# A change to a kernel

A Trainium2 kernel in raw Bass. Each change is traced through the code before it is run; then its result is given, and at the end why.

## The inputs

From the reference program:

~~~python
kernel_name = 'mk_xattn_ffn_d1_seqx_r8_465f9f'
~~~

The reference program's inputs, by name, type and shape:

~~~text
x: float32 [32, 64, 512]
ctx_4096: float32 [32, 64, 512]
L0_xattn_Wq: float32 [512, 4096]
L0_xattn_bq: float32 [4096]
L0_xattn_Wkv: float32 [512, 2048]
L0_xattn_bkv: float32 [2048]
L0_xattn_Wo: float32 [4096, 512]
L0_xattn_bo: float32 [512]
L0_ffn_router_w: float32 [8, 512]
L0_ffn_router_b: float32 [8]
L0_ffn_A: float32 [8, 16, 512]
L0_ffn_Bm: float32 [8, 512, 16]
~~~

## The kernel

This version passes the check below. Parts that the changes do not touch are left out, as marked.

~~~python
from contextlib import ExitStack
from itertools import count
import concourse.bass as bass
import concourse.mybir as mybir
F32 = mybir.dt.float32
F32R = mybir.dt.float32r
ACT = mybir.ActivationFunctionType
ALU = mybir.AluOpType
AX = mybir.AxisListType.X
P = 128
B, L, D = 32, 64, 512
NH, NKV, HD = 32, 8, 128
G = NH // NKV
KC = D // P
TOK = B * L
TILES = TOK // P
UTOK = 512
UNITS = TOK // UTOK
NU = NKV * UNITS
DUOS = UNITS // 2
ND = NU // 2
UB = UTOK // L
PAIRS = UB // 2
QR = 32
# ... lines 25 to 27 left out
CHUNKS = 2 * NKV // KVH // 2
PARTS = 2
PTILES = TILES // PARTS
STEPS = PARTS * CHUNKS
E, R = 8, 16
ER = E * R
FN = ER + E
ETILES = 8
EBATCHES = TILES // ETILES
# ... lines 37 to 40 left out
SLOTS = 3
LN_STEPS = 10
RING = 4
XBUFS = 4
OPS = 7
DUO_TASKS = 2 * OPS + 2 * UT
# ... lines 47 to 50 left out
BUF_OF = {0: 0, 1: 1, 2: 2, 3: 3, 5: 0, 4: 2, 6: 1}
# ... lines 52 to 63 left out
TENSOR_TAIL = parse(
# ... lines 65 to 74 left out
def start_order():
# ... lines 76 to 78 left out
    for j in range(STEPS):
        part, chunk = j // CHUNKS, j % CHUNKS
        for t in range(PTILES):
# ... lines 82 to 88 left out
            if j == STEPS - 1:
# ... lines 90 to 99 left out
    after = {("V", 0, 1): [("S", 8)], ("V", 0, 5): [("S", 12)], ("V", 0, 6): [("n", 8), ("n", 12)],
             ("V", 1, 3): [("n", 10), ("n", 14)],
             ("V", 2, 5): [("S", 0)], ("K", 2, 0, 0): [("S", 4)], ("K", 2, 1, 3): [("n", 0), ("n", 4)]}
# ... lines 103 to 110 left out
def build(nc, x, ctx_in, wq, bq, wkv, bkv, wo, bo, router_w, router_b, A, Bm, out, keys_dram, values_dram):
    ctx = ExitStack()
    with ctx:
# ... lines 114 to 124 left out
        x_dram = nc.dram_tensor("x_dram", (DUOS, OPS, P, 2 * D * 2), F32, kind="Internal").ap()
# ... lines 126 to 130 left out
        y = sb("y", [P, TILES, D])
        c_stage, bias_rows = y[:, 0:PTILES, :], y[0:NH + NKV, PTILES, 0:HD]
        w_h, w_l = sb("w_h", [P, OPS, 2, HALF], F32R), sb("w_l", [P, OPS, 2, HALF], F32R)
# ... lines 134 to 138 left out
        xo = sb("xo", [P, OPS, 2, 2, D], F32R)
        qT_h, qT_l = sb("qT_h", [P, 2, UB, G, L], F32R), sb("qT_l", [P, 2, UB, G, L], F32R)
        oT_h, oT_l = (xo[:, 4 + i].rearrange("p s k n -> p (s k) n") for i in range(2))
        pT_h, pT_l = (xo[:, 6, i].rearrange("p k n -> p (k n)").rearrange("p (n q) -> p n q", n=PAIRS)
                      for i in range(2))
        cT = [tuple(q[:, i].rearrange("p b h l -> p (b h l)").rearrange("p (c n) -> p c n", c=KC) for q in (qT_h, qT_l))
              for i in range(2)]
        (fw_h, bm_h), (fw_l, bm_l) = (
            (m[:, 0:KC * FN].rearrange("p (c n) -> p c n", c=KC), m[:, KC * FN:KC * FN + D])
            for m in (q.rearrange("p u b h l -> p (u b h l)") for q in (qT_h, qT_l)))
        k_raw = sb("k_raw", [P, UB, L])
        kT = sb("kT", [P, UB, 2, L], F32R)
        v_raw = sb("v_raw", [P, PAIRS, HD])
        v_h, v_l = sb("v_h", [P, PAIRS, HD], F32R), sb("v_l", [P, PAIRS, HD], F32R)
# ... lines 153 to 159 stand in the diff
        lg, lg2, sel1, sel2, mark = (
            parts[:, 2, i * ETILES * E:(i + 1) * ETILES * E].rearrange("p (t e) -> p t e", e=E) for i in range(5))
        m1, m2, top, diff, gate1, gate2 = (
            parts[:, 2, 5 * ETILES * E + i * ETILES:5 * ETILES * E + (i + 1) * ETILES] for i in range(6))
        low_or_x = sb("low_or_x", [P, 2 * D])
        half = low_or_x.rearrange("p (c n q) -> p c n q", c=2, q=G * L)
        s = low_or_x.rearrange("p (n l) -> p n l", l=QR)
        xn = low_or_x.rearrange("p (t d) -> p t d", d=D)
        xn_tail = (k_raw.rearrange("p b l -> p (b l)"), raw[:, KC - 1, :])
        row_max, row_sum, other = (sb(name, [P, 2 * D // QR]) for name in ("row_max", "row_sum", "other"))
        stats = sb("stats", [P, TILES, 6])
        mean, apart = sb("mean", [P, TILES]), sb("apart", [P, 4])
        rstd = sb("rstd", [P, TILES])
# ... lines 173 to 180 left out
        w_loaded, wo_loaded, k_loaded, v_loaded = sem("w_loaded"), sem("wo_loaded"), sem("k_loaded"), sem("v_loaded")
        x_loaded = [sem(f"x_loaded{t}") for t in range(TILES)]
        c_loaded = [sem(f"c_loaded{t}") for t in range(PTILES)]
        kv_stored = [sem(f"kv_stored{t}") for t in range(SLOTS)]
        blocks_stored, out_stored = sem("blocks_stored"), sem("out_stored")
        block_loaded = [sem(f"block_loaded{b}") for b in range(XBUFS)]
# ... lines 187 to 189 left out
        small_high, x_high, q_high, k_high = sem("small_high"), sem("x_high"), sem("q_high"), sem("k_high")
# ... lines 191 to 196 left out
        ring_emptied, tile_emptied = sem("ring_emptied"), sem("tile_emptied")
# ... lines 198 to 204 left out
        k_low, v_low, resid_ready, rstd_ready = sem("k_low"), sem("v_low"), sem("resid_ready"), sem("rstd_ready")
        p_low, q_low, diff_ready, diff_low = sem("p_low"), sem("q_low"), sem("diff_ready"), sem("diff_low")
        START = start_order()
# ... lines 208 to 221 left out
        QLOWS = STEPS * KC
        tile_no = {name: n for n, name in enumerate(name for name in START + TENSOR_TAIL if name[0] in ("c", "x", "f"))}
        norm_order = [name for name in START + TENSOR_TAIL if name[0] in ("x", "f")]
        norm_no = {name: n for n, name in enumerate(norm_order)}
        batches = [("x", t) for t in (8, 12, 0, 4)] + [("f", t) for t in range(0, TILES, 4)]
        DUO_TILES = [(8 + i, 12 + i) for i in range(4)] + [(i, 4 + i) for i in range(4)]
        kv_order = [name for name in START if name[0] in "KV"]
        kv_no = {name: m for m, name in enumerate(kv_order)}
        kv_value = []
        for m, name in enumerate(kv_order):
            kv_value.append((kv_value[m - SLOTS] if m >= SLOTS else 0) + (32 if name[0] == "V" else 16))
# ... lines 233 to 238 left out
        def f_tile(t):
            if t < 8:
                two = (xo[:, t // 2, 0, t % 2, :], xo[:, t // 2, 1, t % 2, :])
            elif t < 8 + OPS:
# ... lines 243 to 246 left out
        def block_cols(t, op, part):
            return xo[:, op, part, :, t % 4 * P:(t % 4 + 1) * P]
        def tile_bank(name):
            n = tile_no[name]
# ... lines 251 to 283 left out
        def _(sp):
            def load_w(step, src, col):
                if not isinstance(step, int) or step > 0:
                    sp.wait_ge(wo_low, step * KC)
                sp.dma_start(raw[:], src[:, :, bass.ds(col, D)]).then_inc(w_loaded, 16)
            def load_wo(src, w_done):
                sp.wait_ge(w_low, w_done)
                sp.dma_start(raw[:], src).then_inc(wo_loaded, 16)
            def load_c(t):
                if t >= PTILES:
                    sp.wait_ge(tile_filled, tile_no["c", t - PTILES] + 1)
                sp.dma_start(c_stage[:, t % PTILES, :], c_rows[t * P:(t + 1) * P, :]).then_inc(c_loaded[t % PTILES], 16)
            def load_x(t):
                sp.dma_start(y[:, t, :], x_rows[t * P:(t + 1) * P, :]).then_inc(x_loaded[t], 16)
            def store_kv(name):
                m = kv_no[name]
                sp.wait_ge(ring_emptied, pos[name] + 1)
                part, chunk = name[1] // CHUNKS, name[1] % CHUNKS
                if name[0] == "V":
                    for i in range(2):
                        sp.dma_start(values_v[:, chunk * KVH:(chunk + 1) * KVH, 2 * (part * PTILES + name[2]) + i, :],
                                     kv_stage[i * L:(i + 1) * L, m % SLOTS, :].rearrange("p (g d) -> p g d", d=HD)
                                     ).then_inc(kv_stored[m % SLOTS], 16)
                else:
                    r0, c0 = (chunk * KVH + name[3]) * HD, (part * (PTILES // 4) + name[2]) * UTOK
# ... lines 309 to 319 stand in the diff
            sp.dma_start(bias_rows[0:NH, :], bq.rearrange("(h p) -> h p", p=HD)).then_inc(bias_loaded, 16)
            sp.dma_start(bias_rows[NH:NH + NKV, :], bkv[0:NKV * HD].rearrange("(h p) -> h p", p=HD)).then_inc(bias_loaded, 16)
            sp.dma_start(bv_bc, bkv[NKV * HD:2 * NKV * HD].rearrange("(a d) -> a d", a=1).broadcast_to([P, NKV * HD])
                         ).then_inc(bias_loaded, 16)
            for t in range(4, 8):
                load_c(t)
            for t in range(9, 12):
                load_x(t)
            sp.dma_start(bo_bc, bo.rearrange("(a d) -> a d", a=1).broadcast_to([P, D])).then_inc(bc_loaded, 16)
            sp.dma_start(rb_bc[:], router_b.rearrange("(a d) -> a d", a=1).broadcast_to([P, E])).then_inc(bc_loaded, 16)
            for name in START:
                if name[0] in "KV":
                    if name[0] == "V" and name[2] == 0:
                        load_wo(wkv_v[:, :, name[1] % CHUNKS * D:(name[1] % CHUNKS + 1) * D], name[1] * KC + KC)
                    if name == ("V", 0, 0):
                        sp.wait_ge(ring_filled, pos["bias",] + 1)
                        for t in (8, 12, 13, 14, 15):
                            load_x(t)
                    store_kv(name)
                    if name[0] == "K" and name[2:] == (0, 1):
                        if name[1] + 1 < STEPS:
# ... lines 341 to 350 stand in the diff
                        for t in range(PTILES + 4, TILES):
                            load_c(t)
                if name in (("K", 1, 1, 3), ("V", 2, 4)):
                    last = 11 if name[0] == "K" else 15
                    sp.wait_ge(tile_filled, tile_no["c", last] + 1)
                    for t in range(last - 11, last - 7):
                        load_x(t)
# ... lines 358 to 362 left out
            def load_keys(g, T, u):
                if not isinstance(u, int) or u > 0:
                    sp.wait_ge(k_low, u)
                sp.dma_start(k_raw.rearrange("p b l -> p (b l)"), keys_at(g, T)).then_inc(k_loaded, 16)
            def load_values(g, T, u):
                if not isinstance(u, int) or u > 0:
                    sp.wait_ge(v_low, u)
                for i in range(2):
                    sp.dma_start(v_raw[i * L:(i + 1) * L], values_at(g, T, i)).then_inc(v_loaded, 16)
            def load_block(p, op, used):
                sp.wait_ge(prod_filled, used)
                sp.dma_start(xo[:, BUF_OF[op]].rearrange("p s k n -> p (s k n)").bitcast(F32), x_dram[p, op]
                             ).then_inc(block_loaded[BUF_OF[op]], 16)
            def duo(g, p, first):
                d = g * DUOS + p
                last_group = isinstance(g, int) and g == NKV - 1
                last = last_group and p == DUOS - 1
# ... lines 380 to 397 stand in the diff
                    sp.dma_start(router_rows, router_w).then_inc(small_loaded, 16)
                    for c in range(KC):
                        sp.dma_start(bm_rows.rearrange("p (c e r) -> p c e r", c=KC, e=E)[:, c],
# ... lines 401 to 415 stand in the diff
            duo(0, 0, True)
            duo(0, 1, False)
            with sp.Fori(1, NKV - 1) as g:
                duo(g, 0, False)
                duo(g, 1, False)
            duo(NKV - 1, 0, False)
            duo(NKV - 1, 1, False)
            load_values(NKV - 1, UNITS - 1, NU - 1)
            for t in range(TILES):
                sp.wait_ge(ring_emptied, pos["e", t] + 1)
                sp.dma_start(out_rows[t * P:(t + 1) * P, :], y[:, t, :]).then_inc(out_stored, 16)
            sp.wait_ge(out_stored, 16 * TILES)
        @block.gpsimd
        def _(pool):
# ... lines 430 to 434 left out
            for e in range(E):
                last = nc.gpsimd.memset(rev[:, e:e + 1], float(E - e))
            last.then_inc(const_ready, 1)
# ... lines 438 to 448 left out
            def split_q(g, ops, first):
                for op in ops:
                    pool.wait_ge(w_high, QLOWS + g * OPS + USE_OF[op] + 1)
# ... lines 452 to 471 left out
            def keys_low(u):
                pool.wait_ge(k_high, u + 1)
                low(kT[:, :, 1, :], k_raw[:], kT[:, :, 0, :]).then_inc(k_low, 1)
            def values_low(u):
                pool.wait_ge(v_high, u + 1)
                low(v_l[:], v_raw[:], v_h[:]).then_inc(v_low, 1)
# ... lines 478 to 481 left out
            def differences(i):
                t = DUO_TILES[i][0]
# ... lines 484 to 487 left out
                low(xo[:, 2:6, 1, :, t % 4 * P:(t % 4 + 1) * P], t_mem,
                    xo[:, 2:6, 0, :, t % 4 * P:(t % 4 + 1) * P]).then_inc(diff_low, 1)
            def residual(t):
                pool.wait_ge(xn_ready, norm_no["x", t] + 1)
                nc.gpsimd.tensor_tensor(y[:, t, :], y[:, t, :], bo_bc, ALU.add).then_inc(resid_ready, 1)
            def duo(g, p, first):
                d = g * DUOS + p
                last_group = isinstance(g, int) and g == NKV - 1
                split = p == 1 and not last_group
                if p == 1:
                    split_wo(STEPS + g, [0, 1])
                keys_low(2 * d)
                if not first:
                    shift(2 * d - 1, 1)
                query_low(d, "c11", 0)
                if p == 1:
                    split_wo(STEPS + g, [2])
                if not first:
                    normalise(2 * d - 1, 0)
# ... lines 507 to 512 stand in the diff
                query_low(d, "c21", 1)
                if not first:
                    normalise(2 * d - 1, 1)
                    probs_low(2 * d - 1, 0)
                    probs_low(2 * d - 1, 1)
                query_low(d, "c22", 0)
                query_low(d, "c12", 0)
# ... lines 520 to 547 left out
            for t in (8, 12, 9, 13):
                residual(t)
# ... lines 550 to 553 left out
            for t in (10, 14, 11, 15):
                residual(t)
            split_wo(2, range(KC))
            root("x", 0)
            root("x", 4)
            split_wv(3)
            differences(4)
            split_wo(3, range(KC))
# ... lines 562 to 568 stand in the diff
            with pool.Fori(1, NKV - 1) as g:
                duo(g, 0, False)
                duo(g, 1, False)
            duo(NKV - 1, 0, False)
            duo(NKV - 1, 1, False)
            normalise(NU - 1, 0)
            values_low(NU - 1)
            probs_low(NU - 1, 0)
# ... lines 577 to 580 left out
            root("f", TILES - 8)
            root("f", TILES - 4)
        @block.scalar
        def _(act):
# ... lines 585 to 596 left out
            def split_q(g, ops, first):
                for op in ops:
                    if op in COMBOS:
                        act.wait_ge(combined, g * 4 + COMBOS[op])
                    else:
                        act.wait_ge(w_loaded, (STEPS + g) * 16 + 16)
                    high(w_h[:, op], w_source(op, first)).then_inc(w_high, 1)
            def tile_high(name):
                n, kind, t = tile_no[name], name[0], name[1]
# ... lines 606 to 610 left out
                i = [n for n, two in enumerate(DUO_TILES) if t in two][0]
                cols = slice(t % 4 * P, (t % 4 + 1) * P)
                if t == DUO_TILES[i][0]:
                    if i > 0:
                        act.wait_ge(diff_ready, i)
                    act.copy(x_copy, src)
                    if i == 4:
                        act.wait_ge(blocks_stored, 16 * OPS)
                    high(xo[:, 0:2, 0, :, cols], src.rearrange("p (o k) n -> p o k n", o=2)).then_inc(x_high, 1)
                else:
# ... lines 621 to 626 stand in the diff
                    act.wait_ge(q_low, d * 8)
                act.copy(slot_of("x", r), ring[:, product_slot(p, 1, r), :]).then_inc(copied, 1)
            def query_high(d, c, r):
                act.wait_ge(summed, d * len(SUMS) + SUM_AT[c, r])
                high(q_place(qT_h, c, r), slot_of(c, r).rearrange("p (b l) -> p b l", l=L)).then_inc(q_high, 1)
            def keys_high(u):
                act.wait_ge(k_loaded, u * 16 + 16)
                high(kT[:, :, 0, :], k_raw[:]).then_inc(k_high, 1)
# ... lines 635 to 637 left out
            def values_high(u):
                act.wait_ge(v_loaded, u * 32 + 32)
                high(v_h[:], v_raw[:]).then_inc(v_high, 1)
            def output_high(u, c, i):
                act.wait_ge(o_filled, u * 4 + 2 * c + i + 1)
                if i == 0 and (not isinstance(u, int) or u > 0):
# ... lines 644 to 646 left out
            def swap(dst, src, blocks):
                for q in (0, 2):
                    act.copy(dst[q * QR:(q + 1) * QR, blocks], src[(q + 1) * QR:(q + 2) * QR, blocks])
                    last = act.copy(dst[(q + 1) * QR:(q + 2) * QR, blocks], src[q * QR:(q + 1) * QR, blocks])
                return last
            def copy_half(u, c):
                act.wait_ge(scores_filled, u * 4 + 2 * c + 2)
                act.copy(half[L:P, c], att_s[L:P, :, 0, :])
                act.copy(half[0:L, c], att_s[0:L, :, 1, :]).then_inc(half_copied, 1)
# ... lines 656 to 658 left out
            def exponents(u, c):
                blocks = slice(c * D // QR, (c + 1) * D // QR)
                act.wait_ge(shifted, u * 2 + c + 1)
                nc.scalar.activation(s[:, blocks, :], s[:, blocks, :], ACT.Exp, scale=ATT_SCALE).then_inc(exp_done, 1)
            def swap_sum(u, c):
                act.wait_ge(sum_done, u * 2 + c + 1)
                swap(other, row_sum, slice(c * D // QR, (c + 1) * D // QR)).then_inc(sum_swapped, 1)
            def duo(g, p, first):
# ... lines 667 to 672 stand in the diff
                            act.wait_ge(out_filled, 2 * d * UT - 2 * UT)
                        split_wo(STEPS + g, [c])
                if first:
# ... lines 676 to 684 stand in the diff
                if not first:
                    swap_max(2 * d - 1, 1)
                wo_high_part(2)
                if not first:
                    output_high(2 * d - 2, 0, 0)
                    output_high(2 * d - 2, 0, 1)
                query_high(d, "c11", 0)
                if not first:
# ... lines 693 to 704 left out
                query_high(d, "c22", 0)
                if not first:
                    probs_high(2 * d - 1, 0)
                copy_half(2 * d, 0)
                if split:
                    split_q(g + 1, [0], False)
                if not first:
                    probs_high(2 * d - 1, 1)
# ... lines 713 to 718 stand in the diff
                    output_high(2 * d - 1, 0, 0)
# ... lines 720 to 731 stand in the diff
                swap_sum(2 * d, 1)
                probs_high(2 * d, 0)
                copy_half(2 * d + 1, 0)
# ... lines 735 to 741 stand in the diff
                n = pos.get(name)
                if name[0] in "cx":
                    tile_high(name)
                elif name[0] == "bias":
                    split_wv(0)
                elif name[0] == "V" and name[2] == 2:
                    if name[1] > 0:
                        act.wait_ge(ring_filled, pos["K", name[1] - 1, 1, KVH - 1] + 1)
                    split_wo(name[1], range(KC))
                elif name[0] == "K" and name[2:] == (0, 0):
# ... lines 752 to 758 stand in the diff
                duo(g, 0, False)
                duo(g, 1, False)
            duo(NKV - 1, 0, False)
            duo(NKV - 1, 1, False)
            for name in SCALAR_TAIL:
                kind, n = name[0], pos.get(name)
                if kind == "half":
                    copy_half(NU - 1, 1)
# ... lines 767 to 798 left out
        def _(dve):
            def low(dst, src, high_part):
                return nc.vector.tensor_tensor(dst, src, high_part.bitcast(F32), ALU.subtract)
            def tile_low(name):
                n, kind, t = tile_no[name], name[0], name[1]
                src = tile_bank(name).rearrange("p (c n) -> p c n", c=KC)
                if kind != "x":
                    hi, lo = (c_tile if kind == "c" else f_tile)(t)
                    dve.wait_ge(x_high, n + 1)
                    low(lo, src, hi).then_inc(tile_emptied, 1)
                    return
                i = [n for n, two in enumerate(DUO_TILES) if t in two][0]
                cols = slice(t % 4 * P, (t % 4 + 1) * P)
                dve.wait_ge(x_high, n + 1)
                if t == DUO_TILES[i][0]:
                    low(xo[:, 0:2, 1, :, cols], src.rearrange("p (o k) n -> p o k n", o=2),
                        xo[:, 0:2, 0, :, cols]).then_inc(tile_emptied, 1)
                else:
                    if i > 0:
                        dve.wait_ge(diff_low, i)
# ... lines 819 to 821 left out
                    low(xo[:, 6, 1, :, cols], src[:, 2:4, :], xo[:, 6, 0, :, cols]).then_inc(tile_emptied, 1)
            def keys_or_values(name):
# ... lines 824 to 826 left out
                if m >= SLOTS:
                    dve.wait_ge(kv_stored[m % SLOTS], kv_value[m - SLOTS])
                dve.wait_ge(ring_filled, n + 1)
                chunk = name[1] % CHUNKS
                if name[0] == "V":
                    ins = nc.vector.tensor_tensor(kv_stage[:, m % SLOTS, :], ring[:, n % RING, :],
                                                  bv_bc[:, chunk * D:(chunk + 1) * D], ALU.add)
                else:
                    head = NH + chunk * KVH + name[3]
                    ins = nc.vector.tensor_scalar(kv_stage[:, m % SLOTS, :], ring[:, n % RING, :], bias[:, head:head + 1],
                                                  None, ALU.add)
                ins.then_inc(ring_emptied, 1)
            def combine_w(g, what, first):
                s2, s1, s3, s4 = w_combos(first)
                if what == 1:
                    dve.wait_ge(w_loaded, (STEPS + g) * 16 + 16)
                    if first:
                        dve.wait_ge(diff_low, 8)
                        dve.wait_ge(tile_filled, tile_no["x", 7] + 1)
# ... lines 846 to 883 left out
            def ln_tile(kind, t):
# ... lines 885 to 887 left out
                if n >= 2:
                    dve.wait_ge(tile_filled, tile_no[norm_order[n - 2]] + 1)
                if kind == "f" and t < 2:
                    dve.wait_ge((k_low, wo_low)[t], (NU, (STEPS + NKV) * KC)[t])
# ... lines 892 to 899 left out
            def slot_free(d, name, r):
                if not isinstance(d, int) or d > 0:
                    dve.wait_ge(q_low, d * 8 - 8 + LOW_AT[name, r])
            def y_sum(d, p, r):
                dve.wait_ge(copied, d * 2 + r + 1)
                slot_free(d, "c12", r)
                nc.vector.tensor_tensor(slot_of("y", r), product_of(d, p, 6, r), slot_of("x", r), ALU.add).then_inc(summed, 1)
            def z_sum(g, d, p, r):
                slot_free(d, "c22", r)
                if p == 0 and r == 1:
                    dve.wait_ge(w_low, QLOWS + g * OPS + OPS)
# ... lines 911 to 924 left out
            def s_add(u, c):
                cols = slice(c * D, (c + 1) * D)
                dve.wait_ge(half_copied, u * 2 + c + 1)
                if not isinstance(u, int) or u > 0:
                    dve.wait_ge(p_low, u * 2 - 1 + c)
                whole = sT[:, cols].rearrange("p (n q) -> p n q", n=2)
                nc.vector.tensor_tensor(whole[0:L], att_s[0:L, :, 0, :], half[L:P, c], ALU.add)
                nc.vector.tensor_tensor(whole[L:P], att_s[L:P, :, 1, :], half[0:L, c], ALU.add).then_inc(s_added, 1)
            def s_max(u, c):
                cols, blocks = slice(c * D, (c + 1) * D), slice(c * D // QR, (c + 1) * D // QR)
                dve.wait_ge(s_added, u * 2 + c + 1)
                nc.vector.transpose(low_or_x[:, cols], sT[:, cols]).then_inc(s_turned, 1)
                dve.wait_ge(s_turned, u * 2 + c + 1)
                nc.vector.tensor_reduce(row_max[:, blocks], s[:, blocks, :], AX, ALU.max).then_inc(max_done, 1)
            def s_peak(u, c):
                blocks = slice(c * D // QR, (c + 1) * D // QR)
                dve.wait_ge(max_swapped, u * 2 + c + 1)
                nc.vector.tensor_tensor(row_max[:, blocks], row_max[:, blocks], other[:, blocks],
                                        ALU.max).then_inc(peak_done, 1)
            def s_sum(u, c):
                blocks = slice(c * D // QR, (c + 1) * D // QR)
                dve.wait_ge(exp_done, u * 2 + c + 1)
                nc.vector.tensor_reduce(row_sum[:, blocks], s[:, blocks, :], AX, ALU.add).then_inc(sum_done, 1)
# ... lines 948 to 960 left out
                dve.wait_ge(out_filled, u * UT + i + 1)
                nc.vector.tensor_tensor(y[:, t, :], ring[:, slot, :], y[:, t, :], ALU.add).then_inc(y_added, 1)
            def output_low(u, c, i):
                dve.wait_ge(o_high, u * 4 + 2 * c + i + 1)
                low(out_rows_of(oT_l, c, i), turn[:, i, :].rearrange("p (n h l) -> p n h l", n=2, l=L),
                    out_rows_of(oT_h, c, i)).then_inc(o_low, 1)
            def duo(g, p, first):
# ... lines 968 to 973 stand in the diff
                if p == 0:
                    nc.vector.tensor_copy(g_bias[:], bias[:, bass.ds(g * G, G)]).then_inc(bias_ready, 1)
# ... lines 976 to 990 stand in the diff
                    s_inverse(2 * d - 1, 0)
                z_sum(g, d, p, 0)
                z_sum(g, d, p, 1)
                if not first:
                    s_sum(2 * d - 1, 1)
                query_sum(d, p, "c21", 0)
                query_sum(d, p, "c21", 1)
# ... lines 998 to 1007 left out
                if isinstance(d, int) and d == 1:
                    dve.wait_ge(resid_ready, TILES)
# ... lines 1010 to 1014 left out
                s_add(2 * d, 0)
                query_sum(d, p, "c12", 1)
                s_max(2 * d, 0)
                add(1)
                s_add(2 * d, 1)
                s_peak(2 * d, 0)
                s_max(2 * d, 1)
# ... lines 1022 to 1025 left out
                s_peak(2 * d, 1)
                s_sum(2 * d, 0)
# ... lines 1028 to 1037 left out
                s_sum(2 * d, 1)
                p_turn(2 * d, 0)
                if split:
                    combine_w(g + 1, 3, False)
                add(4)
                add(5)
                if last:
                    ln_stats("f", 0)
# ... lines 1046 to 1057 stand in the diff
                    ln_tile("f", 0)
                    ln_tile("f", 1)
            steps = count(1)
            def chain(ins):
                ins.then_inc(router_step, 1)
                dve.wait_ge(router_step, next(steps))
            def over(v):
                return v.unsqueeze(2).broadcast_to([P, ETILES, E])
# ... lines 1066 to 1071 left out
            def router_choice(batch):
                dve.wait_ge(experts_filled, (batch + 1) * ETILES)
                for bank, ts in expert_banks(batch):
                    n = ts.stop - ts.start
                    last = nc.vector.tensor_tensor(lg[:, ts, :], expert_mem[:, bank, 0:n, ER:FN],
                                                   rb_bc[:].unsqueeze(1).broadcast_to([P, n, E]), ALU.add)
                chain(last)
# ... lines 1079 to 1104 left out
            for name in start_vector_order(START):
# ... lines 1106 to 1122 left out
                if name == ("K", STEPS - 1, 0, 3):
# ... lines 1124 to 1126 left out
            duo(0, 0, True)
            duo(0, 1, False)
            with dve.Fori(1, NKV - 1) as g:
                duo(g, 0, False)
                duo(g, 1, False)
            duo(NKV - 1, 0, False)
            duo(NKV - 1, 1, False)
            for name in VECTOR_TAIL:
# ... lines 1135 to 1144 left out
                elif kind == "sadd":
                    s_add(NU - 1, 1)
                elif kind == "max":
                    s_max(NU - 1, 1)
                elif kind == "peak":
                    s_peak(NU - 1, 1)
                elif kind == "sum":
                    s_sum(NU - 1, name[1] - 2)
# ... lines 1153 to 1183 left out
        def _(pe):
# ... lines 1185 to 1202 left out
            def turn_columns(dst, src, width=P):
                rows = src.shape[0]
                for c in range(KC):
                    last = nc.tensor.transpose(dst[:, c * width:(c + 1) * width], src[:, c * P:(c + 1) * P],
                                               ident[0:rows, 0:rows])
                return last
            def turn_tile(name):
                (kind, t), n = name, tile_no[name]
# ... lines 1211 to 1218 left out
                elif n >= 2:
                    pe.wait_ge(tile_emptied, n - 1 if kind != "f" or t < 12 else n)
                turn_columns(tile_bank(name), src).then_inc(tile_filled, 1)
            def values(name):
# ... lines 1223 to 1225 left out
                pe.wait_ge(tile_emptied, tile_no["c", tile] + 1)
                wait_slot(n)
                tokens_h, tokens_l = c_tile(tile)
                for c in range(KC):
                    if t == 0:
                        pe.wait_ge(w_low, step * KC + c + 1)
                    last = passes(ring[:, n % RING, :], (tokens_h[:, c], tokens_l[:, c]), (wv_h[:, c, :], wv_l[:, c, :]),
                                  c == 0, c == KC - 1)
                last.then_inc(ring_filled, 1)
            def keys(name):
                _, step, b, k = name
                n, cols = pos[name], slice(k * HD, (k + 1) * HD)
                wait_slot(n)
                for c in range(KC):
                    if b == 0 and k == 0:
                        pe.wait_ge(wo_low, step * KC + c + 1)
                    last = passes(ring[:, n % RING, :], (wo_h[:, c, cols], wo_l[:, c, cols]),
                                  (cT[b][0][:, c, :], cT[b][1][:, c, :]), c == 0, c == KC - 1)
                last.then_inc(ring_filled, 1)
# ... lines 1245 to 1256 stand in the diff
                if before == "x":
                    pe.wait_ge(copied, d * 2 + r + 1)
                elif before is not None:
                    pe.wait_ge(summed, d * len(SUMS) + SUM_AT[before, r])
                elif first:
                    pe.wait_ge(ring_emptied, FIRST_UNIT)
                elif second:
                    pe.wait_ge(summed, SUM_AT["c22" if k == 1 else "c12", r])
                else:
                    pe.wait_ge(y_added, d * 8 - 16 + UT + n + 1)
                rows, slot = slice(r * HD, (r + 1) * HD), product_slot(p, k, r)
                for c in range(2):
                    last = passes(ring[:, slot, :], (w_h[:, op, c, rows], w_l[:, op, c, rows]),
                                  (xo[:, buf, 0, c, :], xo[:, buf, 1, c, :]), c == 0, c == 1)
                last.then_inc(prod_filled, 1)
            def out_project(u, slot, i):
                pe.wait_ge(o_low, u * 4 + 2 + i // 2 * 2)
                tok = slice(i * P, (i + 1) * P)
                for h in range(G):
                    last = passes(ring[:, slot, :], (oT_h[:, h, tok], oT_l[:, h, tok]),
                                  (wo_h[:, h, :], wo_l[:, h, :]), h == 0, h == G - 1)
                last.then_inc(out_filled, 1)
            def scores(d, k, c):
                u = 2 * d + k
                pe.wait_ge(q_low, d * 8 + max(LOW_AT[name, 1] for name in (("c12", "c22") if k else ("c11", "c21"))))
                pe.wait_ge(k_low, u + 1)
                if not isinstance(u, int) or u > 0 or c > 0:
                    pe.wait_ge(s_added, u * 2 + c)
                for b in range(4 * c, 4 * c + 4):
                    dst = att_s[:, b // 2 % 2, b % 2, :]
                    q_h, q_l = (q[:, k, b].rearrange("p h l -> p (h l)") for q in (qT_h, qT_l))
                    mm(dst, kT[:, b].rearrange("p i l -> p (i l)"), q_h, start=True, stop=False)
                    last = mm(dst, kT[:, b].rearrange("p i l -> p (i l)"), q_l, start=False, stop=True)
                    if b % 2:
                        last.then_inc(scores_filled, 1)
            def outputs(u, c):
                pe.wait_ge(v_low, u + 1)
                pe.wait_ge(p_low, u * 2 + c + 1)
                if not isinstance(u, int) or u > 0 or c > 0:
                    pe.wait_ge(o_low, u * 4 + 2 * c)
                else:
                    pe.wait_ge(tile_emptied, tile_no["x", 7] + 1)
                for n in range(2 * c, 2 * c + 2):
                    for v, p in ((v_h, pT_h), (v_l, pT_h), (v_h, pT_l)):
                        for i in range(2):
                            keys_of = slice(i * L, (i + 1) * L)
                            last = mm(turn[:, i, n % 2 * G * L:(n % 2 + 1) * G * L], v[keys_of, n, :], p[keys_of, n, :],
                                      start=p is pT_h and v is v_h, stop=p is pT_l)
                            if n % 2 and p is pT_l:
# ... lines 1306 to 1311 stand in the diff
                    if p == 1 and j == 0:
                        pe.wait_ge(wo_low, (STEPS + g) * KC + KC)
                    if j < 4:
                        pe.wait_ge(summed, d * len(SUMS) + SUM_AT[("c22", "c12")[j // 2], j % 2])
                    else:
                        pe.wait_ge(y_added, d * 8 - 8 + j - 4 + 1)
                    out_project(2 * d - 2 + j // UT, out_slot(p, j), j % UT)
                product(g, p, 1, 0)
# ... lines 1320 to 1335 stand in the diff
                out(0)
                scores(d, 0, 0)
                product(g, p, 3, 1)
                out(1)
                scores(d, 0, 1)
                if not first:
                    outputs(2 * d - 1, 0)
                out(2)
                out(3)
                if not first:
# ... lines 1346 to 1355 stand in the diff
                if t in (0, 3):
                    pe.wait_ge(y_added, (NU - 3) * UT + bank + 1)
                elif t in (6, 8):
                    pe.wait_ge(o_low, NU * 4)
                elif t == 11:
                    pe.wait_ge(tile_emptied, tile_no["f", 10] + 1)
                elif t == 14:
                    pe.wait_ge(hw_ready, 1)
                for name in (("A",), ("router",)):
                    pe.wait_ge(ring_emptied, emptied_at[name])
                pe.wait_ge(tile_emptied, tile_no["f", t] + 1)
                f_h, f_l = f_tile(t)
                for c in range(KC):
                    last = passes(expert_mem[:, bank, place, :], (f_h[:, c, :], f_l[:, c, :]),
                                  (fw_h[:, c, :], fw_l[:, c, :]), c == 0, c == KC - 1)
                last.then_inc(experts_filled, 1)
            def turn_products(batch):
                for c in range(2):
# ... lines 1374 to 1376 left out
                    for t in range(4 * c, 4 * c + 4):
                        last = nc.tensor.transpose(ring[:, tail_slot[name], (t % 4) * P:(t % 4 + 1) * P], hw[:, t, :], ident[:])
                    last.then_inc(ring_filled, 1)
# ... lines 1380 to 1401 left out
            pe.wait_ge(tile_emptied, tile_no["x", 7] + 1)
            pe.wait_ge(diff_low, 8)
            duo(0, 0, True)
            duo(0, 1, False)
            with pe.Fori(1, NKV - 1) as g:
                duo(g, 0, False)
                duo(g, 1, False)
            duo(NKV - 1, 0, False)
            duo(NKV - 1, 1, False)
            for name in TENSOR_TAIL:
                kind = name[0]
                if kind == "PV":
                    outputs(NU - 2 + name[1] // 2, name[1] % 2)
# ... lines 1415 to 1455 left out
~~~

## The check

Each version is built for the chip and then run in the instruction-level simulator with its race detector on. The run must end, and the outputs must be finite and agree with the reference within bounds. A version can fail by a data race, a semaphore race, a deadlock, NaN or inf, wrong values, a read of memory that it has not written, or a refusal by the build. The simulator fills memory that was never written with NaN and refuses most reads of bytes that still belong to an earlier tile.

## Change 1, to the kernel above

~~~diff
--- before.py
+++ after.py
@@ -153,7 +153,7 @@
         parts = sb("parts", [P, 7, D])
         kv_stage, bv_bc = parts[:, 0:SLOTS, :], parts[:, SLOTS:SLOTS + 2, :].rearrange("p t d -> p (t d)")
         x_copy = parts[:, 5, :].rearrange("p (c n) -> p c n", c=KC)
-        bo_bc = k_raw.rearrange("p b l -> p (b l)")
+        bo_bc = v_raw.rearrange("p n d -> p (n d)")
         sT = sb("sT", [P, 2 * D])
         t_mem = sT.rearrange("p (o k n) -> p o k n", o=4, k=2)
         hw = parts[:, 0:2, :].rearrange("p t d -> p (t d)").rearrange("p (t n) -> p t n", n=ER)
@@ -309,11 +309,6 @@
                     sp.dma_start(keys_dram[r0:r0 + HD, c0:c0 + UTOK], kv_stage[:, m % SLOTS, :]).then_inc(kv_stored[m % SLOTS], 16)
             def values_weights(step):
                 load_w(step, wkv_v, NKV * HD + step % CHUNKS * D)
-            def store_blocks(duo, pairs_done):
-                sp.wait_ge(diff_low, pairs_done)
-                sp.wait_ge(tile_emptied, tile_no["x", DUO_TILES[pairs_done - 1][1]] + 1)
-                for op in range(OPS):
-                    sp.dma_start(x_dram[duo, op], xo[:, op].rearrange("p s k n -> p (s k n)").bitcast(F32)).then_inc(blocks_stored, 16)
             for t in range(4):
                 load_c(t)
             values_weights(0)
@@ -341,10 +336,6 @@
                             values_weights(name[1] + 1)
                         else:
                             load_w(STEPS, wq_v, 0)
-                        if name[1] == 1:
-                            store_blocks(1, 4)
-                        if name[1] == STEPS - 1:
-                            store_blocks(0, 8)
                 if name[0] == "c" and 4 <= name[1] < PTILES:
                     load_c(name[1] + 4)
                     if name[1] == PTILES - 1:
@@ -380,18 +371,16 @@
                 def product(k):
                     return d * len(PROD) + PROD_AT[k, 1] + 1
                 if first:
-                    sp.wait_ge(blocks_stored, 16 * DUOS * OPS)
+                    for m in range(len(kv_order) - SLOTS, len(kv_order)):
+                        sp.wait_ge(kv_stored[m % SLOTS], kv_value[m])
                 else:
                     load_values(g if p else g - 1, 2 * p - 1 if p else UNITS - 1, 2 * d - 1)
-                load_block(p, 5, product(1))
+                    load_block(p, 5, product(1))
+                    load_block(p, 4, product(6))
+                    load_block(p, 6, product(2))
+                load_keys(g, 2 * p + 1, 2 * d + 1)
                 if p == 0:
                     load_wo(wo_v[:, bass.ds(g * G, G), :], QLOWS + OPS * g + OPS)
-                load_block(p, 4, product(6))
-                if first:
-                    for m in range(len(kv_order) - SLOTS, len(kv_order)):
-                        sp.wait_ge(kv_stored[m % SLOTS], kv_value[m])
-                load_block(p, 6, product(2))
-                load_keys(g, 2 * p + 1, 2 * d + 1)
                 if p == 1 and last_group:
                     sp.wait_ge(wo_low, (STEPS + g) * KC + KC)
                     sp.dma_start(a_rows, A.rearrange("e r d -> (e r) d")).then_inc(small_loaded, 16)
@@ -401,15 +390,18 @@
                                      Bm[:, c * P:(c + 1) * P, :].rearrange("e p r -> p e r")).then_inc(small_loaded, 16)
                 elif p == 1:
                     load_w(STEPS + g + 1, wq_v, (g + 1) * (G * HD))
+                if first:
+                    sp.wait_ge(blocks_stored, 16 * DUOS * OPS)
                 if not last:
                     load_block(1 - p, 0, product(4))
                     load_block(1 - p, 2, product(5))
+                if first:
+                    sp.wait_ge(resid_ready, TILES)
                 load_values(g, 2 * p, 2 * d)
                 if not last:
                     load_block(1 - p, 1, product(3))
                     load_block(1 - p, 3, product(3))
                     load_keys(g + p, 2 - 2 * p, 2 * d + 2)
-            sp.wait_ge(resid_ready, TILES)
             m = kv_no["K", 0, 0, 0]
             sp.wait_ge(kv_stored[m % SLOTS], kv_value[m])
             load_keys(0, 0, 0)
@@ -507,6 +499,9 @@
                 if p == 1:
                     split_wo(STEPS + g, [3])
                 query_low(d, "c11", 1)
+                if first:
+                    residual(3)
+                    residual(7)
                 query_low(d, "c21", 0)
                 if not first:
                     values_low(2 * d - 1)
@@ -562,7 +557,7 @@
             for i in range(5, 8):
                 differences(i)
             split_q(0, list(USE_OF), True)
-            for t in (0, 4, 1, 5, 2, 6, 3, 7):
+            for t in (0, 4, 1, 5, 2, 6):
                 residual(t)
             duo(0, 0, True)
             duo(0, 1, False)
@@ -621,6 +616,11 @@
                     high(xo[:, 6, 0, :, cols], src[:, 2:4, :]).then_inc(x_high, 1)
                     act.wait_ge(diff_ready, i + 1)
                     high(xo[:, 2:6, 0, :, cols], t_mem).then_inc(diff_high, 1)
+            def store_blocks(duo, pairs_done):
+                act.wait_ge(diff_low, pairs_done)
+                act.wait_ge(tile_emptied, tile_no["x", DUO_TILES[pairs_done - 1][1]] + 1)
+                for op in range(OPS):
+                    act.dma_start(x_dram[duo, op], xo[:, op].rearrange("p s k n -> p (s k n)").bitcast(F32)).then_inc(blocks_stored, 16)
             def first_product(d, p, r):
                 act.wait_ge(prod_filled, d * len(PROD) + PROD_AT[1, r] + 1)
                 if not isinstance(d, int) or d > 0:
@@ -667,6 +667,7 @@
                 d = g * DUOS + p
                 last_group = isinstance(g, int) and g == NKV - 1
                 split, last = p == 1 and not last_group, p == 1 and last_group
+                second = isinstance(d, int) and d == 1
                 def wo_high_part(c):
                     if p == 1:
                         if c == 0 and (not isinstance(d, int) or d > 1):
@@ -676,9 +677,13 @@
                     for m in range(len(kv_order) - SLOTS, len(kv_order)):
                         act.wait_ge(kv_stored[m % SLOTS], kv_value[m])
                 wo_high_part(0)
-                first_product(d, p, 0)
+                if not second:
+                    first_product(d, p, 0)
                 keys_high(2 * d)
-                first_product(d, p, 1)
+                if not second:
+                    first_product(d, p, 1)
+                if second:
+                    copy_half(1, 1)
                 if not first:
                     exponents(2 * d - 1, 0)
                 wo_high_part(1)
@@ -713,6 +718,8 @@
                 query_high(d, "c12", 0)
                 query_high(d, "c12", 1)
                 copy_half(2 * d, 1)
+                if first:
+                    keys_high(1)
                 swap_max(2 * d, 0)
                 query_high(d, "c22", 1)
                 if not first:
@@ -720,12 +727,17 @@
                     output_high(2 * d - 1, 0, 1)
                 swap_max(2 * d, 1)
                 exponents(2 * d, 0)
-                keys_high(2 * d + 1)
+                if not first:
+                    keys_high(2 * d + 1)
                 if not first:
                     output_high(2 * d - 1, 1, 0)
                     output_high(2 * d - 1, 1, 1)
                 swap_sum(2 * d, 0)
                 exponents(2 * d, 1)
+                if first:
+                    first_product(1, 1, 0)
+                    first_product(1, 1, 1)
+                    act.wait_ge(blocks_stored, 16 * DUOS * OPS)
                 if split:
                     split_q(g + 1, [2], False)
                 values_high(2 * d)
@@ -735,7 +747,7 @@
                 if split:
                     split_q(g + 1, [1, 3, 5, 4, 6], False)
                 probs_high(2 * d, 1)
-                if not last:
+                if not first and not last:
                     copy_half(2 * d + 1, 1)
                 swap_max(2 * d + 1, 0)
             for name in START:
@@ -752,7 +764,10 @@
                     act.wait_ge(ring_filled, n)
                     if name[1] + 1 < STEPS:
                         split_wv(name[1] + 1)
+                    if name[1] == 1:
+                        store_blocks(1, 4)
             split_q(0, list(USE_OF), True)
+            store_blocks(0, 8)
             duo(0, 0, True)
             duo(0, 1, False)
             with act.Fori(1, NKV - 1) as g:
@@ -968,6 +983,7 @@
                 d = g * DUOS + p
                 last_group = isinstance(g, int) and g == NKV - 1
                 split, last = p == 1 and not last_group, p == 1 and last_group
+                second = isinstance(d, int) and d == 1
                 def add(j):
                     if not first:
                         add_out(2 * d - 2 + j // UT, (2 * p + 2) % UNITS + j // UT, j % UT, out_slot(p, j))
@@ -976,15 +992,21 @@
                     dve.wait_ge(bias_ready, g + 1)
                 if not first:
                     s_peak(2 * d - 1, 0)
-                y_sum(d, p, 0)
-                if not first:
-                    s_max(2 * d - 1, 1)
-                y_sum(d, p, 1)
-                if not first:
-                    s_sum(2 * d - 1, 0)
-                    s_peak(2 * d - 1, 1)
+                if not second:
+                    y_sum(d, p, 0)
+                    if not first:
+                        s_max(2 * d - 1, 1)
+                    y_sum(d, p, 1)
+                    if not first:
+                        s_sum(2 * d - 1, 0)
+                        s_peak(2 * d - 1, 1)
                 query_sum(d, p, "c11", 0)
                 query_sum(d, p, "c11", 1)
+                if second:
+                    s_add(1, 1)
+                    s_max(1, 1)
+                    s_sum(1, 0)
+                    s_peak(1, 1)
                 if not first:
                     output_low(2 * d - 2, 0, 0)
                     output_low(2 * d - 2, 0, 1)
@@ -1046,12 +1068,15 @@
                 s_inverse(2 * d, 1)
                 if split:
                     combine_w(g + 1, 4, False)
+                if first:
+                    y_sum(1, 1, 0)
+                    y_sum(1, 1, 1)
                 s_add(2 * d + 1, 0)
                 p_turn(2 * d, 1)
                 add(6)
                 s_max(2 * d + 1, 0)
                 add(7)
-                if not last:
+                if not first and not last:
                     s_add(2 * d + 1, 1)
                 if last:
                     s_peak(2 * d + 1, 0)
@@ -1245,12 +1270,10 @@
             def product(g, p, k, r):
                 d, op, n = g * DUOS + p, OP_OF[k], PROD_AT[k, r]
                 first, second = isinstance(d, int) and d == 0, isinstance(d, int) and d == 1
-                buf = BUF_OF[op]
+                buf = op if first else BUF_OF[op]
                 if r == 0:
-                    if op >= XBUFS:
-                        pe.wait_ge(block_loaded[buf], d * 32 + 16)
-                    elif not first:
-                        pe.wait_ge(block_loaded[buf], d * 16 if buf == 3 else d * 32)
+                    if not first:
+                        pe.wait_ge(block_loaded[buf], d * 32 if op >= XBUFS else d * 16 if op == 3 else d * 32 - 16)
                     if p == 0:
                         pe.wait_ge(w_low, QLOWS + g * OPS + USE_OF[op] + 1)
                 before = {6: None, 1: None, 2: "x", 7: "y", 4: "c11", 5: "z", 3: "c21"}[k]
@@ -1306,6 +1329,7 @@
                                 last.then_inc(o_filled, 1)
             def duo(g, p, first):
                 d = g * DUOS + p
+                second = isinstance(d, int) and d == 1
                 def out(j):
                     if first:
                         return
@@ -1320,16 +1344,24 @@
                 product(g, p, 1, 1)
                 product(g, p, 6, 0)
                 product(g, p, 6, 1)
-                if not first:
+                if second:
+                    scores(0, 1, 0)
+                elif not first:
                     outputs(2 * d - 2, 0)
                 product(g, p, 2, 0)
                 product(g, p, 2, 1)
+                if second:
+                    scores(0, 1, 1)
                 product(g, p, 7, 0)
                 product(g, p, 7, 1)
                 product(g, p, 4, 0)
-                if not first:
+                if second:
+                    outputs(0, 0)
+                elif not first:
                     outputs(2 * d - 2, 1)
                 product(g, p, 4, 1)
+                if second:
+                    outputs(0, 1)
                 product(g, p, 5, 0)
                 product(g, p, 5, 1)
                 product(g, p, 3, 0)
@@ -1346,10 +1378,12 @@
                     outputs(2 * d - 1, 1)
                 out(4)
                 out(5)
-                scores(d, 1, 0)
+                if not first:
+                    scores(d, 1, 0)
                 out(6)
                 out(7)
-                scores(d, 1, 1)
+                if not first:
+                    scores(d, 1, 1)
             def down(t):
                 batch = t // ETILES
                 bank, place = expert_place(t)
~~~

### Trace

1. The diff, hunk by hunk.
   - `bo_bc` moves from `k_raw` to `v_raw` (both [P, 512] fp32).
   - SP loses `store_blocks` and its two calls.
   - SP `duo`: the first duo loads no blocks 5, 4, 6. `load_keys` for the odd unit moves ahead of `load_wo`. The `kv_stored`, `blocks_stored` and `resid_ready` waits move. The `resid_ready` wait before `load_keys(0, 0, 0)` goes.
   - Pool: `residual(3)` and `residual(7)` move into the first duo.
   - Scalar: `store_blocks` arrives. For duo 1, `first_product` moves into duo 0 and `copy_half(1, 1)` moves from duo 0 into duo 1. `keys_high(1)` is earlier.
   - Vector: for duo 1, `y_sum` moves into duo 0, and `s_add(1, 1)` with its followers moves into duo 1.
   - Tensor: `buf = op if first`, new `block_loaded` values, and `scores(0, 1, *)` and `outputs(0, *)` move into duo 1.

2. `bo_bc` in `v_raw`. Its readers are the `residual` calls. The first overwriter of `v_raw` is `load_values(0, 0, 0)`, which now follows `sp.wait_ge(resid_ready, TILES)`. All 16 residuals, 3 and 7 included, count on that semaphore. `k_raw` then has no earlier tenant in the printed lines, so `load_keys(0, 0, 0)` needs only its `kv_stored` wait. The pool reaches residuals 3 and 7 after `query_low(d, "c11", 1)`, and these need nothing from `load_values`. No cycle appears.

3. `block_loaded` counts. Buffer 0 now receives (1,0) to 16, then (1,5) to 32, then the next block 0 to 48. The waits are op 0 at d=1: 32-16 = 16; op 5 at d=1: 32; op 0 at d=2: 48. They match. Buffers 1 and 2 follow the same pattern. Buffer 3 gets one load per duo: d*16 = 16 at d=1. In duo 0 the products read `xo[:, op]` in place, after PE's `pe.wait_ge(diff_low, 8)` and the `tile_emptied` wait for x 7.

4. Does anything overwrite `xo` blocks 4 to 6 too early in duo 0? `pT` lies in `xo[:, 6]` and `oT` in blocks 4 and 5.
   - `probs_high(0, 0)` comes after `swap_sum(0, 1)`. That depends on `exponents(0, 1)` and so on `scores(0, 0, 1)`, which PE issues after `product(g, p, 3, 1)`. The Trainium skill's TensorE page says MATMULs start and complete in program order, so products 4, 5 and 3 have read their blocks.
   - The DRAM stores of those blocks are covered by `act.wait_ge(blocks_stored, 16 * DUOS * OPS)` = 224, placed before `probs_high(0, 0)`.
   - SP waits for 224 as well before `load_block(1, 0, ...)`. The wait for 112 at i == 4 sees only the first seven stores, because the second set is issued later on the same scalar stream.

5. Scalar's `store_blocks(1, 4)` at ("K", 1, 0, 0) needs x 15 emptied. Whether START places ("x", 15) before that name is decided by omitted lines. No fault can be claimed there.

6. Can duo 0 stall on work that PE does in duo 1?
   - `first_product(1, 1, 0)` waits for `prod_filled` of duo 1's product 1. PE reaches it after `scores(0, 0, 1)`. It needs block (1,0), which SP loads after product 4 of duo 0 and `blocks_stored` 224. It also needs `summed` for c22, whose `query_high` precedes `exponents(0, 0)`. All of these are earlier.
   - `y_sum(1, 1, r)` needs `copied` 3 and 4, which come from those calls.
   - `copy_half(1, 0)` waits for `scores_filled` 6. PE issues `scores(0, 1, 0)` after products 1 and 6 of duo 1, with `s_added` 2 and `k_low` 2. It too proceeds.
   - No cycle appears in the printed lines.

7. `keys_high(1)` now follows `copy_half(0, 1)`, which waits for `scores_filled` 0+2+2 = 4. Both halves of unit 0 have then read `kT`, so overwriting `kT` for unit 1 is ordered.

8. The same question for `keys_high(2)`: is unit 1 finished with `kT` when it runs? The scalar order around the seam of duos 0 and 1 is:
   - the end of duo 0: `copy_half(1, 0)` (`scores_filled` ≥ 6), `probs_high(0, 1)`, then `swap_max(1, 0)`. The call `copy_half(1, 1)` is gone, by `if not first and not last:`.
   - the start of duo 1: `wo_high_part(0)`, then `keys_high(2 * d)` = `keys_high(2)`, and only afterwards `if second: copy_half(1, 1)` (`scores_filled` ≥ 4+2+2 = 8).

   `keys_high` is `act.wait_ge(k_loaded, u * 16 + 16)` followed by `high(kT[:, :, 0, :], k_raw[:])`. It waits for `k_loaded` 48 and nothing else. Before the change, `copy_half(1, 1)` at the end of duo 0 preceded it and supplied the wait for 8.

9. Where does PE read unit 1's keys? `scores(0, 1, 1)` now stands in duo 1 after `product(g, p, 2, 1)`. It reads `kT[:, b]` for b = 4 to 7, both the high and the low part. `keys_high(2)` writes the high part of all eight b.

10. Does another chain order that read before the write?
    - `k_loaded` 48 comes from `load_keys(0, 2, 2)`, the last load of SP's duo 0. It waits for `k_low` 2, meaning that unit 1's keys are split, and follows product 3 of duo 0. Neither implies that unit 1's scores are done.
    - `swap_max(1, 0)` depends through vector's `s_max(1, 0)` on `s_add(1, 0)`. That add raises `s_added` to 3, exactly what `scores(0, 1, 1)` waits for (u*2+c = 3). So the chain shows only that this score may start.
    - `wo_high_part(0)` skips its `out_filled` wait at d = 1, since the test is `d > 1`. What remains is `split_wo(4, [0])`; its body is omitted, but it splits wo, whose `load_wo` in duo 0 waits on `w_low`, not on scores.
    - `probs_high(0, 1)` concerns unit 0.
    - In the other direction, `scores(0, 1, 1)` waits for `k_low` 2, not 3, so the write is not ordered first either.

    Nothing printed closes it. Scalar and PE may touch the same `kT` bytes at once. If the write lands first, columns of unit 1 are scored with unit 2's keys. `keys_low(2)` on the pool, released by `k_high` 3, extends the overlap to the low part of `kT`.

11. Later trips: from d = 2 on, `scores(d, 1, 1)` and `copy_half(2d+1, 1)` stay inside their own duo, ahead of the next `keys_high`. The exposure is at the seam of duos 0 and 1 alone.

12. Vector in duo 1: `s_add(1, 1)` waits for `half_copied` 4 and is placed after c11. Scalar gives it straight after `keys_high(2)`, so this is not a hang. `s_sum(1, 0)` follows `exponents(1, 0)`, which needs `s_peak(1, 0)` at vector's start of duo 1. That order is consistent.

13. Weighing. The waits for blocks, residuals and stores hold in the printed lines, and the unseen position of ("x", 15) is left open. The finding is the unordered pair `keys_high(2)` (scalar write of `kT`) against `scores(0, 1, 1)` (PE read of `kT`), because the `scores_filled` wait for 8 now comes after the write. The race detector should report it before any output is compared. Wrong values would be the consequence if it went unreported.

Verdict before the run: it fails with a data race (chance of passing: 6 in 100).

### Result

The version failed with a data race.

~~~text
RaceCondition: Single-core race (core 0)
WRITE(kT) without proper synchronization with prior op READ(kT) which is PE instruction #1043, but this WRITE is only synchronized with PE instructions through #1029.
Prior Instruction I-5589 :  PE Matmult out=[dt.float32@banks_set+2048:[[4096, 128], [1, 256]]] in=[dt.float32r@qT_l_set+3072:[[4096, 128], [1, 256]], dt.float32r@kT_set+512:[[1024, 128], [1, 128]]] start_tensor_calc=False stop_tensor_calc=True tile_size=(128, 128) tile_position=(0, 0) 
Current Instruction I-1497 : ACT Activation wait:S[k_loaded]>=48 out=[dt.float32r@kT_set:[[1024, 128], [128, 8], [1, 64]]] in=[dt.float32@k_raw_set:[[512, 128], [1, 512]], 0, 1, 0] func=ActivationFunctionType.Copy  update:S[k_high]++1
~~~

## Trying a fix

Steps 8 to 10 found this fault. The ACT write waiting for `k_loaded` 48 is `keys_high(2)`; PE read #1043, at `kT_set+512` and `qT_l_set+3072`, is b = 4 of `scores(0, 1, 1)`. `copy_half(1, 1)` must bring its `scores_filled` wait for 8 ahead of the write.

~~~diff
--- before.py
+++ after.py
@@ -678,11 +678,11 @@
                         act.wait_ge(kv_stored[m % SLOTS], kv_value[m])
                 wo_high_part(0)
-                if not second:
+                if second:
+                    copy_half(1, 1)
+                else:
                     first_product(d, p, 0)
                 keys_high(2 * d)
                 if not second:
                     first_product(d, p, 1)
-                if second:
-                    copy_half(1, 1)
                 if not first:
                     exponents(2 * d - 1, 0)
~~~

With `scores_filled` at 8, both halves of unit 1 have read `kT`, so scalar's write and the pool's later one are ordered. PE reaches `scores(0, 1, 1)` using `copied` 3 and 4, `k_low` 2 and `s_added` 3, all supplied without `keys_high(2)`, so no cycle appears. No count changes. The remaining risk is another fault at the same seam that the first one hid, perhaps around `pT` or `v_h`, whose waits stand partly in left-out lines. Chance of passing: 80 in 100.

The patched version passed the check.

The pass confirms that moving `copy_half(1, 1)` ahead of `keys_high(2)` clears the reported race; the patched version was not run on a chip. The patch cures the fault. It gives up the overlap of that key split with unit 1's scores and keeps the rest of the change, of which no hunk was tested alone. No second place to mend shows in the printed lines. The risk raised around `pT` and `v_h`, partly a guess at left-out lines, did not show.

## Why change 1 failed

The deciding rule comes from the Trainium skill's architecture page: engines synchronize only through semaphores, and unsynchronized access to one memory is a real hazard. Before the change, `copy_half(1, 1)` stood at the end of Scalar's duo 0, just before `swap_max(1, 0)`, and so ahead of the next key split. A chip is exposed to unit 1 being scored with unit 2's keys; not run.

The trace in hindsight. Steps 8 to 10 decided it: they found both ends of the unordered pair and the wait placed too late.

One side claim in step 11 is false. "from d = 2 on, `scores(d, 1, 1)` and `copy_half(2d+1, 1)` stay inside their own duo" fails for the last duo, d = 15: `if not first and not last` skips the call, and `copy_half(NU - 1, 1)` runs in `SCALAR_TAIL`. No later `keys_high` follows it. Step 1 also errs in saying that `outputs(0, *)` and the followers of `s_add(1, 1)` move into duo 1: `outputs(2 * d - 2, ...)`, `s_max(2 * d - 1, 1)`, `s_sum(2 * d - 1, 0)` and `s_peak(2 * d - 1, 1)` already ran there at d = 1, and the diff only puts them later in that duo.

Step 5 left the place of ("x", 15) open, and step 10 met the omitted body of `split_wo`. The pass settles step 5's doubt for the simulator, since the patched version leaves `store_blocks` alone. The bound #1029 shows that `split_wo` supplied no later ordering.

To carry over. When a consumer's wait such as the one in `copy_half` is moved later, check whether it also protected an overwrite of the buffer that its producer reads, on the same engine or on one released by it. If it did, and no other chain of waits orders that read before the overwrite, a wait for the read must stay ahead of the overwrite.
